# A change to a kernel

A Trainium2 kernel in Tile for eight cores. Each change is traced through the code before it is run; then its result is given, and at the end why.

## The reference

~~~python
import numpy as np
import jax
import jax.numpy as jnp
def _softmax(x, axis=-1):
    return jax.nn.softmax(x, axis=axis)
def _gelu(x):
    return jax.nn.gelu(x, approximate=True)
def _silu(x):
    return jax.nn.silu(x)
def _sigmoid(x):
    return jax.nn.sigmoid(x)
def _layernorm(x, axis=-1, eps=1e-05):
    m = jnp.mean(x, axis=axis, keepdims=True)
    v = jnp.var(x, axis=axis, keepdims=True)
    return (x - m) / jnp.sqrt(v + eps)
def _scatter_add(tgt, idx, src, axis=0):
    return tgt.at[idx].add(src)
def _segment_sum(src, seg, n):
    return jax.ops.segment_sum(src, seg, n)
kernel_name = 'mk_seq_preln_d1_jaxref_r8_7f64cf'
def setup_float32(seed: int=0):
    np.random.seed(seed)
    _w = jnp.asarray
    def _L0_attn_setup():
        import jax, jax.numpy as jnp
        import numpy as np
        B, S, D, H = (2, 256, 256, 16)
        HD = D // H
        def _alibi_slopes(num_heads):
            ratio = 2.0 ** (-8.0 / num_heads)
            return ratio ** jnp.arange(1, num_heads + 1, dtype=jnp.float32)
        key = jax.random.key(0)
        ks = jax.random.split(key, 9)
        sd = 1.0 / np.sqrt(D)
        inp = {'x': jax.random.normal(ks[0], (B, S, D), dtype=jnp.float32)}
        for i, name in enumerate(['Wq', 'Wk', 'Wv', 'Wo']):
            inp[name] = jax.random.normal(ks[1 + i], (D, D), dtype=jnp.float32) * sd
        for i, name in enumerate(['bq', 'bk', 'bv', 'bo']):
            inp[name] = jax.random.normal(ks[5 + i], (D,), dtype=jnp.float32) * 0.02
        return inp
    _L0_attn_in = _L0_attn_setup()
    def _L0_ffn_setup():
        import jax, jax.numpy as jnp
        import numpy as np
        EPS = 1e-08
        def _quantize(w):
            gamma = jnp.mean(jnp.abs(w))
            return jnp.clip(jnp.round(w / (gamma + EPS)), -1.0, 1.0)
        def _bitlinear(x, w):
            return jnp.matmul(x, _quantize(w).T)
        key = jax.random.key(0)
        k1, k2, k3, k4 = jax.random.split(key, 4)
        d, h = (256, 704)
        x = jax.random.normal(k1, (4, 256, d), dtype=jnp.float32)
        w1 = jax.random.normal(k2, (h, d), dtype=jnp.float32)
        w2 = jax.random.normal(k3, (h, d), dtype=jnp.float32)
        w3 = jax.random.normal(k4, (d, h), dtype=jnp.float32)
        return {'x': x, 'w1': w1, 'w2': w2, 'w3': w3}
    _L0_ffn_in = _L0_ffn_setup()
    _d = {'L0_attn_x': _L0_attn_in['x'], 'L0_attn_Wq': _L0_attn_in['Wq'], 'L0_attn_bq': _L0_attn_in['bq'], 'L0_attn_Wk': _L0_attn_in['Wk'], 'L0_attn_bk': _L0_attn_in['bk'], 'L0_attn_Wv': _L0_attn_in['Wv'], 'L0_attn_bv': _L0_attn_in['bv'], 'L0_attn_Wo': _L0_attn_in['Wo'], 'L0_attn_bo': _L0_attn_in['bo'], 'L0_ffn_w1': _L0_ffn_in['w1'], 'L0_ffn_w2': _L0_ffn_in['w2'], 'L0_ffn_w3': _L0_ffn_in['w3']}
    _x0 = _d['L0_attn_x']
    _d['L0_attn_x'] = jax.random.normal(jax.random.fold_in(jax.random.key(0), 1), (1, 2048, 256), dtype=_x0.dtype)
    del _x0
    return _d
def reference_float32(L0_attn_x, L0_attn_Wq, L0_attn_bq, L0_attn_Wk, L0_attn_bk, L0_attn_Wv, L0_attn_bv, L0_attn_Wo, L0_attn_bo, L0_ffn_w1, L0_ffn_w2, L0_ffn_w3):
    def _L0_attn_ref(x, Wq, bq, Wk, bk, Wv, bv, Wo, bo):
        import jax, jax.numpy as jnp
        import numpy as np
        B, S, D, H = (2, 256, 256, 16)
        HD = D // H
        def _alibi_slopes(num_heads):
            ratio = 2.0 ** (-8.0 / num_heads)
            return ratio ** jnp.arange(1, num_heads + 1, dtype=jnp.float32)
        b, s, d = x.shape
        def proj(W, bias):
            return (x @ W + bias).reshape(b, s, H, HD).transpose(0, 2, 1, 3)
        q, k, v = (proj(Wq, bq), proj(Wk, bk), proj(Wv, bv))
        scores = jnp.einsum('bhqd,bhkd->bhqk', q, k) / jnp.sqrt(jnp.float32(HD))
        distances = jnp.arange(1 - s, 1, dtype=jnp.float32)
        bias = _alibi_slopes(H)[None, :, None, None] * distances[None, None, None, :]
        scores = scores + bias
        causal = jnp.tril(jnp.ones((s, s), dtype=bool))[None, None]
        scores = jnp.where(causal, scores, jnp.finfo(scores.dtype).min)
        attn = jax.nn.softmax(scores, axis=-1)
        ctx = jnp.einsum('bhqk,bhkd->bhqd', attn, v)
        ctx = ctx.transpose(0, 2, 1, 3).reshape(b, s, d)
        return ctx @ Wo + bo
    def _L0_ffn_ref(x, w1, w2, w3):
        import jax, jax.numpy as jnp
        import numpy as np
        EPS = 1e-08
        def _quantize(w):
            gamma = jnp.mean(jnp.abs(w))
            return jnp.clip(jnp.round(w / (gamma + EPS)), -1.0, 1.0)
        def _bitlinear(x, w):
            return jnp.matmul(x, _quantize(w).T)
        x1 = _bitlinear(x, w1)
        x2 = _bitlinear(x, w2)
        hidden = jax.nn.sigmoid(x1) * x2
        return _bitlinear(hidden, w3)
    x = L0_attn_x
    x = x + _L0_attn_ref(_layernorm(x, axis=-1), L0_attn_Wq, L0_attn_bq, L0_attn_Wk, L0_attn_bk, L0_attn_Wv, L0_attn_bv, L0_attn_Wo, L0_attn_bo)
    x = x + _L0_ffn_ref(_layernorm(x, axis=-1), L0_ffn_w1, L0_ffn_w2, L0_ffn_w3)
    return x
_drawn_inputs = setup_float32
def setup_float32(seed=0):
    import zlib
    import numpy as np
    out = dict(_drawn_inputs(seed))
    spreads = {}
    factors = {'L0_attn_bq': 6.572, 'L0_attn_bk': 8.0}
    for name, (base, spread) in spreads.items():
        noise = np.random.default_rng([zlib.crc32(name.encode()), seed]).standard_normal(out[name].shape)
        drawn = base * np.exp(spread * noise) if base else spread * noise
        out[name] = jnp.asarray(drawn.astype(out[name].dtype))
    for name, factor in factors.items():
        out[name] = (out[name] * factor).astype(out[name].dtype)
    return out
def setup_inputs():
    return {k: jnp.asarray(v).astype(jnp.bfloat16) for k, v in setup_float32(0).items()}
def reference(**inputs):
    out = reference_float32(**{k: v.astype(jnp.float32) for k, v in inputs.items()})
    return jax.tree.map(lambda v: v.astype(jnp.bfloat16), out)
~~~

## The kernel

This version passes the check below. Parts that the changes do not touch are left out, as marked.

~~~python
import contextlib
import numpy as np
import ml_dtypes
import concourse.bass as bass
from concourse import mybir
BF = mybir.dt.bfloat16
F32 = mybir.dt.float32
I32 = mybir.dt.int32
ALU = mybir.AluOpType
ACTF = mybir.ActivationFunctionType
AX = mybir.AxisListType
S, D, H, HD = 2048, 256, 16, 16
NCH, CH = 4, 512
# ... lines 14 to 24 stand in the diff
GROUPS = [list(range(8))]
def input_shard_spec():
    return {}
def _split_bf16(v, n):
    out = []
    r = np.asarray(v, np.float64)
    for _ in range(n):
        a = r.astype(ml_dtypes.bfloat16)
        out.append(a)
        r = r - a.astype(np.float64)
    return out
def _tables():
    j = np.arange(S)
    aug = np.zeros((8, 2, 2, 32, S), ml_dtypes.bfloat16)
    for e in (16, 17):
        aug[:, 0, :, e] = 128 * (j // 128)
        aug[:, 0, :, e + 2] = j % 128
    aug[:, 0, :, 20:23] = 1.0
    for c in range(8):
        for h in range(2):
# ... lines 45 to 47 left out
            aug[c, 1, h, 16] = aug[c, 1, h, 18] = shi
            aug[c, 1, h, 17] = aug[c, 1, h, 19] = slo
            for k, part in enumerate(_split_bf16(-su * j - SHIFT, 3)):
                aug[c, 1, h, 20 + k] = part
    p = np.arange(128)
    tri = np.where(p[:, None] > p[None, :], -1e30, 0.0)
    return aug.reshape(8, 128, S), np.concatenate([np.eye(128), p[:, None] <= p[None, :], tri], 1).astype(ml_dtypes.bfloat16)
class _Task:
    __slots__ = ("eng", "dur", "deps", "fn", "prio", "alloc", "uses", "end", "idx")
class _Sched:
# ... lines 58 to 63 left out
    def add(self, eng, dur, fn, deps=(), prio=0.0, alloc=(), uses=()):
        t = _Task()
        t.eng, t.dur, t.fn, t.prio = eng, dur, fn, prio
        t.deps = [d if isinstance(d, tuple) else (d, None) for d in deps]
        t.alloc, t.uses, t.end, t.idx = list(alloc), [a[1] for a in alloc] + list(uses), None, len(self.tasks)
        for u in t.uses:
            self.users.setdefault(u, []).append(t)
        self.tasks.append(t)
        return t
# ... lines 73 to 94 left out
    def run(self):
        left = list(self.tasks)
        log = []
        while left:
# ... lines 99 to 104 left out
            eng = min(best, key=lambda k: min(e for e, _ in best[k]))
# ... lines 106 to 123 left out
def _layer_with_row_max(tc, ins, out, cst_d, srow_d):
# ... lines 125 to 127 left out
    with contextlib.ExitStack() as st:
        con = st.enter_context(tc.tile_pool(name="s_con", bufs=1))
        wk = st.enter_context(tc.tile_pool(name="s_wk", bufs=2))
        pbig = st.enter_context(tc.psum_pool(name="s_big", bufs=1))
        psm = st.enter_context(tc.psum_pool(name="s_sm", bufs=2))
        def ct(shape, dt, name):
            return con.tile(shape, dt, name=name)
# ... lines 135 to 137 left out
        ident, tri = cst[:, 0:128], cst[:, 128:256]
        ones = ct([128, 128], BF, "s_ones")
# ... lines 140 to 146 left out
        def layernorm(src, dst):
            stt = wk.tile([128, 6], F32, name="s_stt")
            mv = wk.tile([128, 2], F32, name="s_mv")
# ... lines 150 to 155 left out
        def transposed(src, dst):
            tp = psm.tile([128, 2, 128], BF, name="s_tp", tag="s")
# ... lines 158 to 166 left out
        with tc.For_i(0, H) as h:
# ... lines 168 to 195 left out
            for t in range(NT):
                n = 128 * (t + 1)
                sc = pbig.tile([128, S], F32, name="s_sc", tag="b")
# ... lines 199 to 207 left out
                pr = wk.tile([128, S], BF, name="s_pr")
                nc.scalar.activation(pr[:, 0:n], sc[:, 0:n], ACTF.Exp, bias=mx[:, 1:2])
                pT = wk.tile([128, S], BF, name="s_pT")
                for a in range(0, t + 1, 4):
                    m = min(4, t + 1 - a)
                    tp = psm.tile([128, 512], BF, name="s_tq", tag="s")
# ... lines 214 to 216 left out
                cx = psm.tile([128, 17], F32, name="s_cx", tag="s")
                for kb in range(t + 1):
                    nc.tensor.matmul(cx[:], lhsT=pT[:, 128 * kb:128 * kb + 128], rhs=v[:, kb], start=(kb == 0), stop=(kb == t))
                rz = wk.tile([128, 1], F32, name="s_rz")
                nc.vector.reciprocal(out=rz[:], in_=cx[:, 16:17])
                nc.vector.tensor_scalar(out=ctx[:, t, bass.ds(h * 16, 16)], in0=cx[:, 0:16], scalar1=rz[:], scalar2=None, op0=ALU.mult)
        wst = ct([128, 2, D], BF, "s_wo")
        nc.sync.dma_start(out=wst[:], in_=ins["L0_attn_Wo"].rearrange("(k p) d -> p k d", k=2))
        bo = ct([1, D], BF, "s_bo")
# ... lines 226 to 228 left out
        for i, n in enumerate(("w1", "w2", "w3")):
            P, A, B = (88, 8, D) if i < 2 else (128, 2, FF)
# ... lines 231 to 244 left out
            if i < 2:
                for a in range(8):
                    tp = psm.tile([128, 2, 88], BF, name="s_tw", tag="s")
# ... lines 248 to 250 left out
            else:
                for m in range(6):
                    pp = 128 if m < 5 else 64
                    tp = psm.tile([128, 2, 128], BF, name="s_t3", tag="s")
# ... lines 255 to 257 left out
        for t in range(NT):
# ... lines 259 to 262 left out
            po = psm.tile([128, D], F32, name="s_po", tag="s")
# ... lines 264 to 289 left out
def kernel(tc, ins, outs):
# ... lines 291 to 298 left out
    def own(ap):
        return ap[bass.ds(pid, 1)].squeeze(0)
# ... lines 301 to 303 left out
    with contextlib.ExitStack() as st:
        con = st.enter_context(tc.tile_pool(name="con", bufs=1))
        wk = st.enter_context(tc.tile_pool(name="wk", bufs=2))
        pP = st.enter_context(tc.tile_pool(name="pP", bufs=5))
        psc = st.enter_context(tc.psum_pool(name="psc", bufs=3))
        pctx = st.enter_context(tc.psum_pool(name="pctx", bufs=1))
        pm = st.enter_context(tc.psum_pool(name="pm", bufs=1))
        def ct(shape, dt, name):
            return con.tile(shape, dt, name=name)
        xg = [ct([128, 2, 512], BF, f"xg{c}") for c in range(2)]
        xg2 = ct([128, 2, 2, 512], BF, "xg2")
        gsum = ct([1, 8, 4], F32, "gsum")
        w12g = ct([128, 8, 2, 2, 88], BF, "w12g")
        w3g = ct([128, 8, 6, 32], BF, "w3g")
        gcnt = ct([1, 8, 4], F32, "gcnt")
        cA = ct([128, 2, 128], BF, "cA")
        cB = [ct([128, 2, 64], BF, f"cB{c}") for c in range(2)]
        oA = ct([128, 8, D], BF, "oA")
        oB = [ct([64, 8, D], BF, f"oB{c}") for c in range(2)]
        shared = [t[:] for t in [xg[1], xg2, gsum, w12g, w3g, gcnt, cA, oA] + cB + oB]
        st.enter_context(tc.manual_schedule())
        cc = st.enter_context(tc.collective(replica_groups=GROUPS, sems=12, shared_outs=shared))
        sem = dict(zip(("x1", "x2", "ws", "w", "c0", "c1", "c2", "c3", "oA", "oB0", "oB1", "g"), cc.sems))
# ... lines 327 to 381 stand in the diff
        ones = ct([128, 128], BF, "ones")
        nc.gpsimd.memset(ones[:], 1.0)
        onesf = ct([128, 128], F32, "onesf")
        nc.gpsimd.memset(onesf[:], 1.0)
        wab = ct([128, 4], F32, "wab")
        nc.gpsimd.memset(wab[:], 0.0)
        KQ = [ct([128, CH], BF, f"KQ{c}") for c in range(NCH)]
        KR = [ct([128, CH], BF, f"KR{c}") for c in range(NCH)]
        QR = [ct([128, CH], BF, f"QR{c}") for c in range(NCH)]
        bcol = ct([128, 1], F32, "bcol")
        xnTo = [ct([128, 2, 2, 64], BF, f"xnTo{a}") for a in range(2)]
        xnt = [ct([128, D], BF, f"xn{a}") for a in range(2)]
        stt = ct([128, 6, 6], F32, "stt")
        mv = ct([128, 6, 2], F32, "mv")
        rs = ct([128, 6, 2], F32, "rs")
        xnl = ct([128, 4, D], BF, "xnl")
        nmr = ct([128, 4], F32, "nmr")
        def stats(i, src):
            P = src.shape[0]
            nc.vector.bn_stats(out=stt[0:P, i], in_=src)
            nc.vector.bn_aggr(out=mv[0:P, i], in_=stt[0:P, i])
        def rstd(a, b):
            P = 64 if a == 4 else 128
            nc.vector.tensor_scalar(out=rs[0:P, a:b, 0], in0=mv[0:P, a:b, 1], scalar1=1e-5, scalar2=None, op0=ALU.add)
            nc.gpsimd.tensor_tensor(out=rs[0:P, a:b, 1], in0=rs[0:P, a:b, 0], in1=mhalf[0:P, 0:b - a], op=ALU.pow)
        def apply(eng, i, src, dst):
            P = dst.shape[0]
            eng.tensor_scalar(out=dst, in0=src, scalar1=mv[0:P, i, 0:1], scalar2=rs[0:P, i, 1:2], op0=ALU.subtract, op1=ALU.mult)
        def nm(a, b):
            nc.vector.scalar_tensor_tensor(out=nmr[:, a:b], in0=mv[:, a:b, 0], scalar=-1.0, in1=rs[:, a:b, 1], op0=ALU.mult, op1=ALU.mult)
        def act_apply(t):
            nc.scalar.activation(xnl[:, t], xl[:, t], ACTF.Identity, bias=nmr[:, t:t + 1], scale=rs[:, t, 1:2])
        pkA = psc.tile([128, CA], F32, name="pkA", tag="sc")
        pkB = pm.tile([128, CH - CA], F32, name="pkB", tag="m")
        def ln_first():
# ... lines 417 to 464 stand in the diff
        for i in range(NWARM):
            nc.tensor.matmul(warm[:], lhsT=zz[:, 0:128], rhs=zz[:], start=True, stop=True)
        ln_first()
        sch = _Sched(FREE0, {"sc": 3, "m": 1, "cx": 1, "pt": 6})
        pool_of = {"sc": (psc, "sc"), "m": (pm, "m"), "cx": (pctx, "cx")}
        add = sch.add
        V, T, A, PO, SP = nc.vector, nc.tensor, nc.scalar, nc.gpsimd, nc.sync
        tl = {}
        def ps(key, pool, shape, dt, name):
            p, tag = pool_of[pool]
            tl[key] = p.tile(shape, dt, name=name, tag=tag)
            return tl[key]
        def later(f, *a, **k):
            return lambda: f(*a, **k)
        def send(deps, prio, dst, src, name, inc, **pat):
            def fn():
                for d_, s_ in zip(dst, src):
                    cc.remote_dma_broadcast_einops(d_, s_, remote_sem=sem[name], **pat)
                cc.wait_inc(sem[name], inc, acquire=acq)
# ... lines 484 to 507 stand in the diff
            return wkq[:, k].rearrange("p a b c -> p (a b c)")
        def proj1(dep, prio):
            def aug0():
                a_ = ps("p1a", "sc", [128, CA], F32, "p1a")
                T.matmul(a_[:], lhsT=ident, rhs=aug[1][:, 0:CA], start=True, stop=False)
            def mk(k):
                if k == 0:
                    ps("p1b", "m", [128, CH - CA], F32, "p1b")
                T.matmul(tl["p1a"][:], lhsT=wk2(k), rhs=xnT(1, k)[:, 0:CA], start=False, stop=(k == 1))
                T.matmul(tl["p1b"][:], lhsT=wk2(k), rhs=xnT(1, k)[:, CA:CH], start=(k == 0), stop=(k == 1))
            t0 = add("PE", 0.15, aug0, [dep], prio, alloc=[("sc", "p1a")])
            t1 = add("PE", 0.43, later(mk, 0), [t0, dep], prio, alloc=[("m", "p1b")], uses=["p1a"])
            t2 = add("PE", 0.43, later(mk, 1), [t1], prio, uses=["p1a", "p1b"])
            r = []
            for dst, rr in ((KQ[1], slice(0, 64)), (QR[1], slice(64, 128))):
                r.append(add("ACT", 0.3, lambda dst=dst, rr=rr: A.activation(dst[0:64, 0:CA], tl["p1a"][rr], ACTF.Identity, bias=bcol[rr]), [t2], prio, uses=["p1a"]))
                r.append(add("DVE", 0.46, lambda dst=dst, rr=rr: V.scalar_tensor_tensor(out=dst[0:64, CA:CH], in0=tl["p1b"][rr], scalar=bcol[rr], in1=aug[1][rr, CA:CH], op0=ALU.add, op1=ALU.add), [t2], prio, uses=["p1b"]))
            QK[1] = r
            for dst, rr, q in ((QR[1], slice(64, 128), QR1), (KR[1], slice(0, 64), KR1)):
                q.append(add("ACT", 0.3, lambda dst=dst, rr=rr: A.activation(dst[64:128, 0:CA], tl["p1a"][rr], ACTF.Identity, bias=bcol[rr]), r, prio + 0.5, uses=["p1a"]))
                q.append(add("DVE", 0.46, lambda dst=dst, rr=rr: V.scalar_tensor_tensor(out=dst[64:128, CA:CH], in0=tl["p1b"][rr], scalar=bcol[rr], in1=aug[1][rr, CA:CH], op0=ALU.add, op1=ALU.add), r, prio + 0.5, uses=["p1b"]))
        def proj(c, dep, prio):
            key = f"kq{c}"
            def mk(k):
                if k == 0:
                    ps(key, "m", [128, 512], F32, "psm")
# ... lines 534 to 540 stand in the diff
            QK[c] = r
        def proj_v(c, deps, prio):
            key = f"v{c}"
            def mk():
                pv = ps(key, "m", [128, 4, 32], F32, "pv")
                for t in range(4):
                    for k in range(2):
                        T.matmul(pv[:, t], lhsT=xnT(c, k)[:, 128 * t:128 * t + 128], rhs=wst[:, 2, k], start=(k == 0), stop=(k == 1))
            t = add("PE", 0.25, mk, deps, prio, alloc=[("m", key)])
            VV[c] = add("DVE", 0.2, lambda: V.tensor_copy(out=vaug[c][:, :, :, 0:16], in_=tl[key][:].rearrange("p t (h e) -> p t h e", h=2)), [t], prio, uses=[key])
        glist = []
        for c in range(NCH):
            banks = [[(h, kb, 0)] for kb in range(4 * c) for h in range(2)]
# ... lines 554 to 557 left out
            for i, g in enumerate(gs):
                glist.append((c, g, i == 0, i == len(gs) - 1))
# ... lines 560 to 563 left out
        E_, AV_, M_, CTX, LASTS = {}, {}, {}, {}, []
        def scores(gis):
            for gi in gis:
                c, g, _, _ = glist[gi]
                ps(("s", gi), "sc", [128, 2, 512], F32, "sc")
            for gi in gis:
                c, g, _, _ = glist[gi]
                sc = tl["s", gi]
                for b, pieces in enumerate(g):
                    off = 0
                    for (h, kb, q0) in pieces:
# ... lines 575 to 578 left out
                        pr = slice(32 * rg, 32 * rg + 32)
# ... lines 580 to 590 left out
        def av(gi):
            c, g, first, last = glist[gi]
            if first:
                ps(("cx", c), "cx", [128, 4, 2, 32], F32, "cx")
            cx = tl["cx", c]
# ... lines 596 to 602 left out
        def attention(c):
# ... lines 604 to 610 left out
            for gp in gps:
# ... lines 612 to 617 left out
                pr = gp[0] - 2.0
# ... lines 619 to 633 left out
        def normalise(c, dep, gi):
            pr = PRN[c]
            rz = rzall[:, c]
# ... lines 637 to 639 left out
            if cs is not None:
                dep = add("DVE", 0.21, lambda: V.tensor_copy(out=cs[:], in_=tl["cx", c][:, :, :, 0:17]), [dep], gi - 3.0, uses=[("cx", c)])
            else:
                u = [("cx", c)]
            def src():
                return cs if cs is not None else tl["cx", c]
            t1 = add("DVE", 0.12, lambda: V.reciprocal(out=rz, in_=src()[:, :, :, 16:17]), [dep], pr, uses=u)
            t2 = add("DVE", 0.2, lambda: V.tensor_tensor(out=cn[:], in0=src()[:, :, :, 0:16], in1=rz.broadcast_to([128, 4, 2, 16]), op=ALU.mult), [t1], pr, uses=u)
            key = f"ct{c}"
            pool = "m" if c < NCH - 1 else "sc"
            def tr():
                tp = ps(key, pool, [32, 512], BF, "tpc")
                for t in range(4):
                    T.transpose(tp[:, t * 128:(t + 1) * 128], cn[:, t].rearrange("p h e -> p (h e)"), ident)
            t3 = add("PE", 0.4, tr, [t2], pr, alloc=[(pool, key)])
            t4 = add("DVE", 0.33, lambda: V.tensor_copy(out=cT[c][:], in_=tl[key][:]), [t3], pr, uses=[key])
            dst = cA[:, :, 64 * (1 - c):64 * (2 - c)] if c < 2 else cB[c - 2][:]
            def fn():
                for h in range(2):
                    cc.remote_dma_broadcast_einops(dst[:, h], cT[c][16 * h:16 * h + 16], remote_sem=sem[f"c{c}"], rearrange="R p (S f) -> S (R p) f")
                cc.wait_inc(sem[f"c{c}"], 32, acquire=[dst])
# ... lines 661 to 677 left out
        def ffn_weights():
            sums = []
            for d_, s_, du in ((wa12[:], w12s[0:88].rearrange("p i d -> p (i d)"), 0.2), (wa3[:], w3s[:], 0.25)):
                sums.append(add("DVE", du, later(V.tensor_scalar, out=d_.bitcast(I16), in0=s_.bitcast(I16), scalar1=0x7FFF, scalar2=None, op0=ALU.bitwise_and), [TF], 2.0))
# ... lines 682 to 690 left out
            t = add("DVE", 0.07, lambda: V.tensor_copy(out=wab[:, 0:3], in_=tl["pa"][:, 0:3]), [t], 3.5, uses=["pa"])
            t = add("PE", 0.1, lambda: T.matmul(ps("p1", "m", [1, 4], F32, "ps1")[:], lhsT=onesf[:, 0:1], rhs=wab[:], start=True, stop=True), [t], 5.0, alloc=[("m", "p1")])
            ws = ct([1, 4], F32, "ws")
            t = add("DVE", 0.07, lambda: V.tensor_copy(out=ws[:], in_=tl["p1"][:]), [t], 5.0, uses=["p1"])
            t = send([t], 5.0, [gsum[:]], [ws[:]], "ws", 16, repeat="R p f -> S p R f")
            t = add("DVE", 0.1, lambda: V.tensor_reduce(out=gsr[:], in_=gsum[:].rearrange("p r f -> p f r"), axis=AX.X, op=ALU.add), [(t, W)], 8.0)
            t = add("PE", 0.1, lambda: T.matmul(ps("p2", "m", [128, 4], F32, "ps2")[:], lhsT=onesf[0:1, :], rhs=gsr[:], start=True, stop=True), [t], 8.0, alloc=[("m", "p2")])
            t = add("DVE", 0.07, lambda: V.tensor_scalar(out=wth[:, 0:3], in0=tl["p2"][:, 0:3], scalar1=1.0 / (FF * D), scalar2=1e-8, op0=ALU.mult, op1=ALU.add), [t], 8.0, uses=["p2"])
            t0 = add("DVE", 0.07, lambda: V.tensor_scalar(out=wth[:, 3:6], in0=wth[:, 0:3], scalar1=-0.5, scalar2=None, op0=ALU.mult), [t], 8.0)
            t = add("DVE", 0.07, lambda: V.tensor_scalar(out=wth[:, 0:3], in0=wth[:, 0:3], scalar1=0.5, scalar2=None, op0=ALU.mult), [t0], 8.0)
            q = []
            for i, s_, t_, d_, P, da, db in ((2, w3s[:], tmp3[:], w3r[:], 32, 0.31, 0.86), (0, w12s[0:88, 0], tmp[:, 0], w12q[:, 0], 88, 0.2, 0.4), (1, w12s[0:88, 1], tmp[:, 1], w12q[:, 1], 88, 0.2, 0.4)):
                u = add("DVE", da, later(V.tensor_scalar, out=t_, in0=s_, scalar1=wth[0:P, 3 + i:4 + i], scalar2=None, op0=ALU.is_lt), [t], 9.0)
                q.append(add("DVE", db, later(V.scalar_tensor_tensor, out=d_, in0=s_, scalar=wth[0:P, i:i + 1], in1=t_, op0=ALU.is_gt, op1=ALU.subtract), [u], 9.0))
            pm_ = []
            for a, b, m in ((0, 80, 5), (80, 88, 1)):
                dv = w3q[:, 8 * a:8 * b].rearrange("p (m r e) -> p r m e", m=m, r=8)
                pm_.append(add("POOL", 0.7 if m == 5 else 0.13, later(PO.tensor_copy, out=dv, in_=w3r[:].rearrange("p (r h) -> p r h", r=8)[:, :, a:b].rearrange("p r (m e) -> p r m e", m=m)), [q[0]], 9.0))
            def tr():
                tp = ps("tpw", "m", [128, 2, 2, 88], BF, "tpw")
                for k in range(2):
                    for i in range(2):
                        T.transpose(tp[:, k, i], w12q[:, i, k * 128:(k + 1) * 128], ident[0:88, 0:88])
            t = add("PE", 0.3, tr, q[1:], 11.0, alloc=[("m", "tpw")])
            o1 = add("DVE", 0.25, lambda: V.tensor_copy(out=w12o[:], in_=tl["tpw"][:]), [t], 11.0, uses=["tpw"])
            def tr3():
                tp = ps("tpv", "m", [128, 6, 32], BF, "tpv")
                for m in range(6):
                    n = 16 if m < 5 else 8
                    T.transpose(tp[0:8 * n, m], w3q[:, 128 * m:128 * m + 8 * n], ident[0:32, 0:32])
# ... lines 721 to 723 left out
            t = add("PE", 0.25, tr3, pm_, 12.0, alloc=[("m", "tpv")])
            o2 = add("DVE", 0.25, ev3, [t], 12.0, uses=["tpv"])
            def snd():
                cc.remote_dma_broadcast_einops(w12g[:].rearrange("p s k i h -> p s (k i h)"), w12o[:].rearrange("p k i h -> p (k i h)"), remote_sem=sem["w"], repeat="R p f -> S p R f")
                cc.remote_dma_broadcast_einops(w3g[:].rearrange("p s m d -> p s (m d)"), w3o[:].rearrange("p m d -> p (m d)"), remote_sem=sem["w"], repeat="R p f -> S p R f")
                cc.wait_inc(sem["w"], 32, acquire=[w12g[:], w3g[:]])
            t = add("POOL", 0.6, snd, [o1, o2], 12.0)
            loc = []
            for i in range(2):
                for k in range(2):
                    loc.append(add("POOL", 0.76, later(PO.tensor_copy, out=w12T[:, k, i, 0:640].rearrange("p (m r e) -> p r m e", m=5, r=8), in_=w12g[:, :, k, i, 0:80].rearrange("p r (m e) -> p r m e", m=5)), [(t, W + 0.5)], 17.0))
                    loc.append(add("POOL", 0.1, later(PO.tensor_copy, out=w12T[:, k, i, 640:704].rearrange("p (r e) -> p r e", r=8), in_=w12g[:, :, k, i, 80:88]), [(t, W + 0.5)], 17.0))
            WG["T"], WG["g"] = loc, (t, W + 0.5)
        xbA = ct([128, D], F32, "xbA")
# ... lines 738 to 755 stand in the diff
            y = ct([P, D], F32, "y" + nm)
            stt = ct([P, 6], F32, "st" + nm)
            mv = ct([P, 2], F32, "mv" + nm)
            sm = ct([P, 2], F32, "sm" + nm)
            xn2 = ct([P, D], BF, "xn2" + nm)
            x2T = ct([128, 2, P], BF, "x2T" + nm)
            th = ct([128, 6, P], F32, "th" + nm)
            hd = ct([128, 6, P], BF, "hd" + nm)
            ob = ct([P, D], BF, "ob" + nm)
            pr = iter(prs)
            p = next(pr)
            def k(x):
                return x + nm
            def wo_(h):
                if h == 0:
                    ps(k("po"), pl[0], [P, D], F32, "po")
                T.matmul(tl[k("po")][:], lhsT=cl[:, h], rhs=wo[:, h], start=(h == 0), stop=(h == 1))
            if not tail:
                t = add("PE", 0.22, later(wo_, 0), ctx + XB, p, alloc=[(pl[0], k("po"))])
                t = add("PE", 0.22, later(wo_, 1), [t], p, uses=[k("po")])
                ty = add("DVE", 0.34, lambda: V.tensor_tensor(out=y[:], in0=tl[k("po")][:], in1=xb, op=ALU.add), [t], p, uses=[k("po")])
                y_ = lambda: y[:]
                yu = []
# ... lines 779 to 791 stand in the diff
                yu = [k("po")]
            t = add("DVE", 0.34, lambda: V.bn_stats(out=stt[:], in_=y_()), [ty], p, uses=yu)
            t = add("DVE", 0.07, later(V.bn_aggr, out=mv[:], in_=stt[:]), [t], p)
            t = add("DVE", 0.07, later(V.tensor_scalar, out=sm[:, 0:1], in0=mv[:, 1:2], scalar1=1e-5, scalar2=None, op0=ALU.add), [t], p)
            t = add("POOL", 0.45, later(PO.tensor_tensor, out=sm[:, 1:2], in0=sm[:, 0:1], in1=mhalf[0:P, 0:1], op=ALU.pow), [t], p - 20)
            t = add("DVE", 0.32, lambda: V.tensor_scalar(out=xn2[:], in0=y_(), scalar1=mv[:, 0:1], scalar2=sm[:, 1:2], op0=ALU.subtract, op1=ALU.mult), [t], p, uses=yu)
            ycp = [add("ACT", 0.45, lambda: A.activation(y[:], tl[k("po")][:], ACTF.Identity), [t], p, uses=yu)] if tail else []
            p = next(pr)
            def tr():
                tp = ps(k("t2"), pl[1], [128, 2, P], BF, "tp2")
                for kk in range(2):
                    T.transpose(tp[:, kk], xn2[:, kk * 128:(kk + 1) * 128], ident[0:P, 0:P])
            t = add("PE", 0.22 * f32, tr, [t], p, alloc=[(pl[1], k("t2"))])
            tx = add("DVE", 0.2, lambda: V.tensor_copy(out=x2T[:], in_=tl[k("t2")][:]), [t], p, uses=[k("t2")])
            def parts(ms):
                full = [m for m in ms if m < 5]
                r = [(128, slice(full[0], full[-1] + 1), slice(0, len(full)))]
                if 5 in ms:
                    r.append((64, slice(5, 6), slice(len(full), len(full) + 1)))
                return r
            hds = []
            for ms in (((0, 1, 2), (3, 4, 5)) if P == 128 else (tuple(range(6)),)):
                for i in range(2):
                    p = next(pr)
                    key = k(f"f{i}{ms[0]}")
                    pool = pl[2 + i]
                    def mm(j, i=i, ms=ms, key=key, pool=pool):
# ... lines 819 to 831 left out
                    else:
                        def gate(ms=ms, key=key):
                            for (pp, a, b) in parts(ms):
                                V.scalar_tensor_tensor(out=hd[0:pp, a], in0=th[0:pp, a], scalar=1.0, in1=tl[key][0:pp, b], op0=ALU.add, op1=ALU.mult)
                        hds.append(add("DVE", 0.5, gate, [t, tt], p, uses=[key]))
            p = next(pr)
            def o_(m):
                if m == 0:
                    ps(k("p2"), pl[4], [P, D], F32, "p2")
                pp = 128 if m < 5 else 64
                T.matmul(tl[k("p2")][:], lhsT=hd[0:pp, m], rhs=w3g[0:pp, :, m], start=(m == 0), stop=(m == 5))
            for m in range(6):
                t = add("PE", 0.22, later(o_, m), hds + [WG["g"]] if m == 0 else [t], p, alloc=[(pl[4], k("p2"))] if m == 0 else (), uses=[] if m == 0 else [k("p2")])
            t = add("DVE", 0.34, lambda: V.scalar_tensor_tensor(out=ob[:], in0=tl[k("p2")][:], scalar=0.5, in1=y[:], op0=ALU.mult, op1=ALU.add), [t] + ycp, p, uses=[k("p2")])
            t = send([t], p, [oall[:]], [ob[:]], osem, 16, repeat="R p f -> S p R f")
            for c, a in stores:
                add("SP", 0.4, later(SP.dma_start, out=out[c * CH:(c + 1) * CH, :].rearrange("(r p) d -> p r d", r=8), in_=oall[a:a + 64]), [(t, W)], 100.0)
        gok = ct([128, 2, 8 * NCH], F32, "gok")
        gsm = ct([128, 4], F32, "gsm")
        gout = ct([1, 4], F32, "gout")
        gt = ct([1, 1], F32, "gt")
        nc.gpsimd.memset(gsm[:], 0.0)
        def guard(pr):
            rzf = rzall[:].rearrange("p c t h o -> p (c t h o)")
            t = add("DVE", 0.08, later(V.tensor_scalar, out=gok[:, 0], in0=rzf, scalar1=1e-30, scalar2=None, op0=ALU.is_ge), [CTX[c, "rz"] for c in range(NCH)], pr)
            t = add("DVE", 0.08, later(V.scalar_tensor_tensor, out=gok[:, 1], in0=rzf, scalar=1e30, in1=gok[:, 0], op0=ALU.is_le, op1=ALU.mult), [t], pr)
            t = add("DVE", 0.08, later(V.tensor_reduce, out=gsm[:, 0:1], in_=gok[:, 1], axis=AX.X, op=ALU.add), [t], pr)
            t = add("PE", 0.1, lambda: T.matmul(ps("psg", "sc", [1, 4], F32, "psg")[:], lhsT=onesf[:, 0:1], rhs=gsm[:], start=True, stop=True), [t], pr, alloc=[("sc", "psg")])
            t = add("DVE", 0.08, lambda: V.tensor_copy(out=gout[:], in_=tl["psg"][:]), [t], pr, uses=["psg"])
# ... lines 861 to 887 stand in the diff
    with tc.If(bad == 1):
        _layer_with_row_max(tc, ins, out, cst_d, srow_d)
    keep.close()
~~~

## The check

Each version is built for the chip and then run in the instruction-level simulator with its race detector on. The run must end, and the outputs must be finite and agree with the reference within bounds. A version can fail by a data race, a semaphore race, a deadlock, NaN or inf, wrong values, a read of memory that it has not written, or a refusal by the build. The simulator fills memory that was never written with NaN and refuses most reads of bytes that still belong to an earlier tile. Tile gives a tile its slot at its first write; tiles of one tag take their slots in the order in which the code first writes them, while other ready work may be reordered; a deadlock over slots is found when the kernel is built. The race detector takes semaphore waits and drains, with what follows from them, as order. Queue order serves between TensorE's matmuls and transposes, except in the row-tile case below; on another engine it does not order a compute instruction's write after an earlier compute instruction's read, whatever the distance. It also counts as data races, when nothing orders them, two engines on one PSUM bank and 32-partition quadrant, reads included; two matmuls from different row tiles of one tiling mode into one bank and quadrant; and two Pool instructions in which different Q7 cores both read or both write the same 16 partitions, the cores being counted from each operand's start partition. A wait on an engine's compute instruction covers its earlier compute instructions. Most reads of SBUF or PSUM bytes last written under another tensor's name are refused, padding included.

## Change 1, to the kernel above

~~~diff
--- before.py
+++ after.py
@@ -14,11 +14,10 @@
 FF = 704
 CA = 192
 NWARM = 14
-FREE0 = {"PE": 16.9, "ACT": 17.6, "DVE": 18.0, "POOL": 17.0, "SP": 17.0}
-TQ0 = 18.0
-TW = 19.0
-TX = 18.4
-TF = 18.0
+FREE0 = {"PE": 17.0, "ACT": 17.3, "DVE": 18.0, "POOL": 18.2, "SP": 17.0}
+TQ0 = 17.6
+TX, TX2 = 17.0, 20.4
+TF = 19.0
 SD, TD, AD = 0.54, 0.11, 0.31
 PRN = (5.0, 11.0, 22.0, -50.0)
 SHIFT = 40.0
@@ -327,55 +326,46 @@
         xo = [ct([128, D], BF, f"xo{a}") for a in range(2)]
         xown = own(x.rearrange("(c s p) d -> s c p d", s=8, p=64))
         xl = ct([128, 4, D], BF, "xl")
-        for t, eng in ((0, nc.sync), (2, nc.scalar)):
-            eng.dma_start(out=xl[:, t:t + 2], in_=x[128 * t:128 * t + 256].rearrange("(t p) d -> p t d", p=128))
-        nc.scalar.preload_act_table_set("exp_and_others")
         wst = ct([128, 3, 2, 32], BF, "wst")
         wsrc = [own(ins[n].rearrange("(k p) (s e) -> s p k e", p=128, s=8)) for n in ("L0_attn_Wq", "L0_attn_Wk", "L0_attn_Wv")]
         cst = ct([128, 256], BF, "cst")
         ident = cst[:, 0:128]
         keep01 = cst[:, 128:256]
-        bst = ct([1, 2, 32], BF, "bst")
+        bcb = ct([128, 1], BF, "bcb")
         aug = [ct([128, CH], BF, f"aug{c}") for c in range(NCH)]
         asrc = own(aug_d)
+        w12s = ct([128, 2, D], BF, "w12s")
+        w3s = ct([32, FF], BF, "w3s")
+        wo = ct([128, 2, D], BF, "wo")
+        bvt = ct([128, 2], BF, "bvt")
+        bo = ct([1, D], BF, "bo")
+        xB = ct([64, 2, D], BF, "xB")
         def load_aug(c):
             nc.sync.dma_start(out=aug[c][:], in_=asrc[:, c * CH:(c + 1) * CH])
-        w12s = ct([128, 2, D], BF, "w12s")
-        w3s = ct([32, FF], BF, "w3s")
-        nc.scalar.dma_start(out=xo[0][0:64], in_=xown[1])
+        for t, eng in ((0, nc.sync), (2, nc.scalar)):
+            eng.dma_start(out=xl[:, t:t + 2], in_=x[128 * t:128 * t + 256].rearrange("(t p) d -> p t d", p=128))
+        nc.sync.dma_start(out=xo[0][0:64], in_=xown[1])
+        nc.scalar.preload_act_table_set("exp_and_others")
         nc.scalar.dma_start(out=cst[:], in_=cst_d[:, 0:256])
         nc.sync.dma_start(out=wst[:, 1], in_=wsrc[1])
         nc.sync.dma_start(out=wst[:, 0], in_=wsrc[0])
-        for q, n in enumerate(("L0_attn_bq", "L0_attn_bk")):
-            nc.sync.dma_start(out=bst[:, q], in_=own(ins[n].rearrange("(s o e) -> s o e", s=8, o=1)))
         load_aug(0)
+        for q, n in enumerate(("L0_attn_bk", "L0_attn_bq")):
+            src = own(ins[n].rearrange("(s h e o) -> s h e o", s=8, h=2, o=1))
+            for h in range(2):
+                (nc.sync if q else nc.scalar).dma_start(out=bcb[64 * q + 32 * h:64 * q + 32 * h + 16], in_=src[h])
         for c2 in range(2):
             nc.sync.dma_start(out=xo[1][64 * c2:64 * c2 + 64], in_=xown[2 + c2])
         nc.sync.dma_start(out=wst[:, 2], in_=wsrc[2])
         load_aug(1)
-        wo = ct([128, 2, D], BF, "wo")
-        for h in range(2):
-            nc.sync.dma_start(out=wo[:, h], in_=ins["L0_attn_Wo"].rearrange("(r h e) d -> h r e d", r=8, h=2)[h])
-        bvt = ct([128, 2], BF, "bvt")
-        for h in range(2):
-            nc.sync.dma_start(out=bvt[:, h:h + 1], in_=ins["L0_attn_bv"].rearrange("(r h e o) -> h r e o", r=8, h=2, o=1)[h])
-        bo = ct([1, D], BF, "bo")
-        nc.sync.dma_start(out=bo[:], in_=ins["L0_attn_bo"].rearrange("(o d) -> o d", o=1))
-        load_aug(2)
-        nc.sync.dma_start(out=xo[0][64:128], in_=xown[0])
-        load_aug(3)
-        xB = ct([64, 2, D], BF, "xB")
-        for c2 in range(2):
-            nc.sync.dma_start(out=xB[:, c2], in_=xown[2 + c2])
-        for i, n in enumerate(("L0_ffn_w1", "L0_ffn_w2")):
-            nc.gpsimd.dma_start(out=w12s[0:88, i], in_=own(ins[n].rearrange("(s p) d -> s p d", s=8)))
-        nc.gpsimd.dma_start(out=w3s[:], in_=own(ins["L0_ffn_w3"].rearrange("(s p) f -> s p f", s=8)))
         mhalf = ct([128, 2], F32, "mhalf")
         nc.gpsimd.memset(mhalf[:], -0.5)
         wkq = ct([128, 2, 2, 2, 32], BF, "wkq")
         nc.gpsimd.memset(wkq[:], 0.0)
-        brow = ct([1, 2, 2, 32], BF, "brow")
-        nc.gpsimd.memset(brow[:], 0.0)
+        bscl = ct([128, 1], F32, "bscl")
+        nc.gpsimd.memset(bscl[0:64], 1.0)
+        nc.gpsimd.memset(bscl[64:128], 0.25)
+        nc.gpsimd.memset(bcb[:], 0.0)
         vaug = [ct([128, 4, 2, 17], BF, f"vaug{c}") for c in range(NCH)]
         for c in range(NCH):
             nc.gpsimd.memset(vaug[c][:], 1.0)
@@ -417,48 +407,53 @@
             stats(0, xl[:, 0])
             stats(1, xl[:, 1])
             rstd(0, 2)
+            stats(4, xo[0][0:64])
+            rstd(4, 5)
             stats(2, xl[:, 2])
-            stats(3, xl[:, 3])
             nm(0, 2)
-            rstd(2, 4)
             act_apply(0)
             act_apply(1)
-            stats(4, xo[0][0:64])
-            rstd(4, 5)
+            stats(3, xl[:, 3])
+            rstd(2, 4)
+            apply(nc.vector, 4, xo[0][0:64], xnt[0][0:64])
+            tp = pctx.tile([128, 2, 192], BF, name="tp", tag="cx")
+            for k in range(2):
+                nc.tensor.transpose(tp[:, k, 0:64], xnt[0][0:64, k * 128:(k + 1) * 128], ident[0:64, 0:64])
             for i, q, f in ((0, 1, 1.0), (1, 0, 0.25)):
-                nc.gpsimd.tensor_scalar(out=wkq[:, :, i, :, 0:16], in0=wst[:, q].rearrange("p k (h e) -> p k h e", h=2), scalar1=f, scalar2=None, op0=ALU.mult)
+                nc.vector.tensor_scalar(out=wkq[:, :, i, :, 0:16], in0=wst[:, q].rearrange("p k (h e) -> p k h e", h=2), scalar1=f, scalar2=None, op0=ALU.mult)
+            nc.vector.tensor_copy(out=xnTo[0][:, 1], in_=tp[:, :, 0:64])
+            cc.remote_dma_broadcast_einops(xg[1][:], xnTo[0][:, 1], remote_sem=sem["x1"], repeat="R p k f -> S p k (R f)")
+            cc.wait_inc(sem["x1"], 16, acquire=[xg[1][:]])
+            for i, n in enumerate(("L0_ffn_w1", "L0_ffn_w2")):
+                nc.gpsimd.dma_start(out=w12s[0:88, i], in_=own(ins[n].rearrange("(s p) d -> s p d", s=8)))
+            nc.gpsimd.dma_start(out=w3s[:], in_=own(ins["L0_ffn_w3"].rearrange("(s p) f -> s p f", s=8)))
             apply(nc.vector, 2, xl[:, 2], xnl[:, 2])
             apply(nc.vector, 3, xl[:, 3], xnl[:, 3])
-            for i, q, f in ((0, 1, 1.0), (1, 0, 0.25)):
-                nc.gpsimd.tensor_scalar(out=brow[:, i, :, 0:16], in0=bst[:, q].rearrange("p (h e) -> p h e", h=2), scalar1=f, scalar2=None, op0=ALU.mult)
-            apply(nc.vector, 4, xo[0][0:64], xnt[0][0:64])
             tps = [psc.tile([128, 512], BF, name=f"tpx{k}", tag="sc") for k in range(2)]
             for k in range(2):
                 for t in range(4):
                     nc.tensor.transpose(tps[k][:, t * 128:(t + 1) * 128], xnl[:, t, k * 128:(k + 1) * 128], ident)
-            tp = pctx.tile([128, 2, 64], BF, name="tp", tag="cx")
-            for k in range(2):
-                nc.tensor.transpose(tp[:, k], xnt[0][0:64, k * 128:(k + 1) * 128], ident[0:64, 0:64])
-            for k in range(2):
-                nc.vector.tensor_copy(out=xg[0][:, k], in_=tps[k][:])
-            nc.vector.tensor_copy(out=xnTo[0][:, 1], in_=tp[:])
-            cc.remote_dma_broadcast_einops(xg[1][:], xnTo[0][:, 1], remote_sem=sem["x1"], repeat="R p k f -> S p k (R f)")
-            cc.wait_inc(sem["x1"], 16, acquire=[xg[1][:]])
+            nc.vector.tensor_copy(out=xg[0][:, 0], in_=tps[0][:])
+            nc.scalar.copy(out=xg[0][:, 1], in_=tps[1][:])
             for pk, a, b in ((pkA, 0, CA), (pkB, CA, CH)):
                 nc.tensor.matmul(pk[:], lhsT=ident, rhs=aug[0][:, a:b], start=True, stop=False)
-            bias_cols()
+            nc.vector.tensor_tensor(out=bcol[:], in0=bcb[:], in1=bscl[:], op=ALU.mult)
             for k in range(2):
                 for pk, a, b in ((pkA, 0, CA), (pkB, CA, CH)):
                     nc.tensor.matmul(pk[:], lhsT=wkq[:, k].rearrange("p a b c -> p (a b c)"), rhs=xnT(0, k)[:, a:b], start=False, stop=(k == 1))
+            stats(5, xo[1][:])
+            rstd(5, 6)
             for dst, r in ((KQ[0], slice(0, 64)), (QR[0], slice(64, 128))):
                 nc.scalar.activation(dst[0:64, 0:CA], pkA[r], ACTF.Identity, bias=bcol[r])
                 nc.vector.tensor_scalar(out=dst[0:64, CA:CH], in0=pkB[r], scalar1=bcol[r], scalar2=None, op0=ALU.add)
+            apply(nc.vector, 5, xo[1][:], xnt[1][:])
+            for k in range(2):
+                nc.tensor.transpose(tp[:, k, 64:192], xnt[1][:, k * 128:(k + 1) * 128], ident)
+            nc.vector.tensor_copy(out=xnTo[1][:].rearrange("p c k r -> p k c r"), in_=tp[:, :, 64:192].rearrange("p k (c r) -> p k c r", c=2))
+            cc.remote_dma_broadcast_einops(xg2[:].rearrange("p c k r -> p (c k) r"), xnTo[1][:].rearrange("p c k r -> p (c k) r"), remote_sem=sem["x2"], repeat="R p k f -> S p k (R f)")
+            cc.wait_inc(sem["x2"], 16, acquire=[xg2[:]])
         def xnT(c, k):
             return xg[c][:, k] if c < 2 else xg2[:, c - 2, k]
-        def bias_cols():
-            pb = pctx.tile([128, 1], F32, name="pb", tag="cx")
-            nc.tensor.matmul(pb[:], lhsT=brow[:].rearrange("p a b c -> p (a b c)"), rhs=ones[0:1, 0:1], start=True, stop=True)
-            nc.vector.tensor_copy(out=bcol[:], in_=pb[:])
         zz = ct([128, 512], BF, "zz")
         nc.vector.memset(zz[:], 0.0)
         warm = pctx.tile([128, 512], F32, name="warm", tag="cx")
@@ -484,24 +479,6 @@
             acq = [d_ for d_ in dst]
             return add("POOL", 0.3 * len(dst), fn, deps, prio)
         W = 2.1
-        def ln_send(a, dep, prio):
-            P = (64, 128)[a]
-            key = f"xs{a}"
-            def tr():
-                tp = ps(key, "m", [128, 2, P], BF, "tp")
-                for k in range(2):
-                    T.transpose(tp[:, k], xnt[a][0:P, k * 128:(k + 1) * 128], ident[0:P, 0:P])
-            def ev():
-                tp = tl[key]
-                if a == 0:
-                    V.tensor_copy(out=xnTo[0][:, 1], in_=tp[:])
-                else:
-                    V.tensor_copy(out=xnTo[1][:].rearrange("p c k r -> p k c r"), in_=tp[:].rearrange("p k (c r) -> p k c r", c=2))
-            t = add("PE", 0.2, tr, [dep], prio, alloc=[("m", key)])
-            e = add("DVE", 0.2, ev, [t], prio, uses=[key])
-            if a == 0:
-                return send([e], prio, [xg[1][:]], [xnTo[0][:, 1]], "x1", 16, repeat="R p k f -> S p k (R f)")
-            return send([e], prio, [xg2[:].rearrange("p c k r -> p (c k) r")], [xnTo[1][:].rearrange("p c k r -> p (c k) r")], "x2", 16, repeat="R p k f -> S p k (R f)")
         QK, VV, KRT, QR1, KR1 = {}, {}, [], [], []
         QK[0] = [TQ0]
         def wk2(k):
@@ -534,7 +511,7 @@
                 T.matmul(tl[key][:], lhsT=wk2(k), rhs=xnT(c, k), start=(k == 0), stop=(k == 1))
             t1 = add("PE", 0.43, later(mk, 0), [dep], prio, alloc=[("m", key)])
             t2 = add("PE", 0.43, later(mk, 1), [t1], prio, uses=[key])
-            e = add("DVE", 0.66, lambda: V.scalar_tensor_tensor(out=KQ[c][:], in0=tl[key][:], scalar=bcol[:], in1=aug[c][:], op0=ALU.add, op1=ALU.add), [t2], prio, uses=[key])
+            e = add("DVE", 0.66, lambda: V.scalar_tensor_tensor(out=KQ[c][:], in0=tl[key][:], scalar=bcol[:], in1=aug[c][:], op0=ALU.add, op1=ALU.add), [t2, LD[f"aug{c}"]], prio, uses=[key])
             r = []
             for dst, src in ((QR[c][0:64], KQ[c][64:128]), (QR[c][64:128], KQ[c][64:128]), (KR[c][64:128], KQ[c][0:64])):
                 r.append((add("SP", 0.55, later(SP.dma_start, out=dst, in_=src), [e], prio), 1.9))
@@ -738,18 +715,23 @@
         xbB = ct([64, 2, D], F32, "xbB")
         XB, BVB = [], []
         bvb = ct([128, 2, 128], BF, "bvb")
+        xhl = ct([128, D], BF, "xhl")
+        ii = ct([128, 64], BF, "ii")
         def resid(pr):
-            b = [add("DVE", 0.16, later(V.tensor_scalar, out=bvb[:, h], in0=ones[:], scalar1=bvt[:, h:h + 1], scalar2=None, op0=ALU.mult), [TW], pr) for h in range(2)]
-            BVB.extend(b)
+            b = [add("DVE", 0.16, later(V.tensor_scalar, out=bvb[:, h], in0=ones[:], scalar1=bvt[:, h:h + 1], scalar2=None, op0=ALU.mult), [LD[f"bv{h}"]], pr) for h in range(2)]
             def mk(h):
                 if h == 0:
                     ps("pbb", "m", [128, D], F32, "pbb")
                 T.matmul(tl["pbb"][:], lhsT=(bvb[:, 0], bvb[:, 1], ones[0:1, :])[h], rhs=(wo[:, 0], wo[:, 1], bo[:])[h], start=(h == 0), stop=(h == 2))
             for h in range(3):
-                t = add("PE", 0.22, later(mk, h), b if h == 0 else [t], pr, alloc=[("m", "pbb")] if h == 0 else (), uses=["pbb"])
-            XB.append(add("DVE", 0.34, lambda: V.tensor_tensor(out=xbA[:], in0=xo[0][:], in1=tl["pbb"][:], op=ALU.add), [t], pr, uses=["pbb"]))
-            for c in range(1):
-                XB.append(add("DVE", 0.34, lambda c=c: V.tensor_tensor(out=xbB[:, c], in0=xB[:, c], in1=tl["pbb"][0:64], op=ALU.add), [t], pr, uses=["pbb"]))
+                t = add("PE", 0.22, later(mk, h), b + [LD["wo0"], LD["wo1"], LD["bo"]] if h == 0 else [t], pr, alloc=[("m", "pbb")] if h == 0 else (), uses=["pbb"])
+            XB.append(add("DVE", 0.34, lambda: V.tensor_tensor(out=xbA[:], in0=xo[0][:], in1=tl["pbb"][:], op=ALU.add), [t, LD["xo"]], pr, uses=["pbb"]))
+            for c in range(2):
+                XB.append(add("DVE", 0.34, lambda c=c: V.tensor_tensor(out=xbB[:, c], in0=xB[:, c], in1=tl["pbb"][0:64], op=ALU.add), [t, LD[f"xB{c}"]], pr, uses=["pbb"]))
+            h1 = add("DVE", 0.2, later(V.tensor_copy, out=xhl[0:64], in_=xbB[:, 1]), XB[-1:], pr + 5)
+            BVB.append(add("DVE", 0.34, later(V.tensor_tensor, out=xhl[64:128], in0=xbB[:, 1], in1=xhl[0:64], op=ALU.subtract), [h1], pr + 5))
+            BVB.append(add("DVE", 0.08, later(V.tensor_copy, out=ii[0:64], in_=ident[0:64, 0:64]), [0.0], pr + 5))
+            BVB.append(add("DVE", 0.08, later(V.tensor_copy, out=ii[64:128], in_=ident[64:128, 64:128]), [0.0], pr + 5))
         def ffn(P, cl, ctx, xb, oall, osem, stores, prs, pl, tail=False):
             nm = osem
             f32 = P / 128
@@ -779,13 +761,10 @@
             else:
                 def pre():
                     po = ps(k("po"), pl[0], [P, D], F32, "po")
-                    T.matmul(po[:], lhsT=ident[0:P, 0:P], rhs=xb, start=True, stop=False)
-                    for h in range(2):
-                        T.matmul(po[:], lhsT=bvb[:, h, 0:P], rhs=wo[:, h], start=False, stop=False)
-                    T.matmul(po[:], lhsT=ones[0:1, 0:P], rhs=bo[:], start=False, stop=False)
+                    T.matmul(po[:], lhsT=ii[:], rhs=xhl[:], start=True, stop=False)
                 def wot(h):
                     T.matmul(tl[k("po")][:], lhsT=cl[:, h], rhs=wo[:, h], start=False, stop=(h == 1))
-                t = add("PE", 0.6, pre, BVB + [CTX[3, "rz"]], p + 10, alloc=[(pl[0], k("po"))])
+                t = add("PE", 0.22, pre, BVB + [CTX[3, "rz"]], p + 10, alloc=[(pl[0], k("po"))])
                 for h in range(2):
                     ty = t = add("PE", 0.15, later(wot, h), [t] + ctx, p, uses=[k("po")])
                 y_ = lambda: tl[k("po")][:]
@@ -861,27 +840,31 @@
             t = send([t], pr, [gcnt[:]], [gout[:]], "g", 16, repeat="R p f -> S p R f")
             t = add("DVE", 0.08, lambda: V.tensor_reduce(out=gt[:], in_=gcnt[:, :, 0], axis=AX.X, op=ALU.add), [(t, W)], pr)
             add("DVE", 0.08, later(V.tensor_scalar, out=flag[:], in0=gt[:], scalar1=float(8 * 128 * 8 * NCH), scalar2=None, op0=ALU.is_lt), [t], pr)
+        wosrc = ins["L0_attn_Wo"].rearrange("(r h e) d -> h r e d", r=8, h=2)
+        bvsrc = ins["L0_attn_bv"].rearrange("(r h e o) -> h r e o", r=8, h=2, o=1)
         proj_v(0, [TQ0], 0.5)
         proj1(TX, -1.5)
-        d5 = [add("DVE", 0.34, later(V.bn_stats, out=stt[:, 5], in_=xo[1][:]), [0.0], -1.2)]
-        d5.append(add("DVE", 0.07, later(V.bn_aggr, out=mv[:, 5], in_=stt[:, 5]), d5[-1:], -1.2))
-        d5.append(add("DVE", 0.07, later(V.tensor_scalar, out=rs[:, 5, 0:1], in0=mv[:, 5, 1:2], scalar1=1e-5, scalar2=None, op0=ALU.add), d5[-1:], -1.2))
-        d5.append(add("POOL", 0.45, later(PO.tensor_tensor, out=rs[:, 5, 1:2], in0=rs[:, 5, 0:1], in1=mhalf[:, 0:1], op=ALU.pow), d5[-1:], -1.2))
-        d5.append(add("DVE", 0.27, later(apply, V, 5, xo[1][:], xnt[1][:]), d5[-1:], 0.0))
-        x2 = ln_send(1, d5[-1], -1.0)
+        LD = {}
+        for key, fn in (("wo0", later(SP.dma_start, out=wo[:, 0], in_=wosrc[0])), ("wo1", later(SP.dma_start, out=wo[:, 1], in_=wosrc[1])),
+                        ("bv0", later(SP.dma_start, out=bvt[:, 0:1], in_=bvsrc[0])), ("bv1", later(SP.dma_start, out=bvt[:, 1:2], in_=bvsrc[1])),
+                        ("bo", later(SP.dma_start, out=bo[:], in_=ins["L0_attn_bo"].rearrange("(o d) -> o d", o=1))),
+                        ("aug2", later(load_aug, 2)), ("aug3", later(load_aug, 3)),
+                        ("xo", later(SP.dma_start, out=xo[0][64:128], in_=xown[0])),
+                        ("xB0", later(SP.dma_start, out=xB[:, 0], in_=xown[2])), ("xB1", later(SP.dma_start, out=xB[:, 1], in_=xown[3]))):
+            LD[key] = (add("SP", 0.55, fn, [0.0], 1.0 + 0.01 * len(LD)), 2.0)
         ffn_weights()
         proj_v(1, [TX], 4.0)
-        proj(2, (x2, W), 2.0)
-        proj_v(2, [(x2, W)], 9.5)
+        proj(2, TX2, 2.0)
+        proj_v(2, [TX2], 9.5)
         resid(1.0)
-        proj(3, (x2, W), 7.0)
-        proj_v(3, [(x2, W)], 17.0)
+        proj(3, TX2, 7.0)
+        proj_v(3, [TX2], 17.0)
         KRT.append((add("SP", 0.55, later(SP.dma_start, out=KR[0][64:128], in_=KQ[0][0:64]), list(QK[0]), 0.0), 1.9))
         for c in range(NCH):
             attention(c)
         ffn(128, cA, [CTX[0], CTX[1]], xbA[:], oA, "oA", ((1, 0), (0, 64)), (16.0, 18.0, 20.0, 21.0, 22.0, 23.0, 25.0), ("m", "m", "m", "m", "m"))
-        ffn(64, cB[0], [CTX[2]], xbB[:, 0], oB[0], "oB0", ((2, 0),), (26.0, 28.0, 30.0, 32.0, 34.0), ("m", "m", "m", "m", "m"))
-        ffn(64, cB[1], [CTX[3]], xB[:, 1], oB[1], "oB1", ((3, 0),), (-50.0,) * 5, ("cx", "sc", "sc", "sc", "sc"), True)
+        ffn(64, cB[0], [CTX[2]], xbB[:, 0], oB[0], "oB0", ((2, 0),), (24.0, 26.0, 34.0, 34.0, 34.0), ("m", "m", "m", "m", "m"))
+        ffn(64, cB[1], [CTX[3]], None, oB[1], "oB1", ((3, 0),), (-50.0,) * 5, ("cx", "sc", "sc", "sc", "sc"), True)
         guard(-10.0)
         sch.run()
     bad = nc.values_load(flag[:], min_val=0, max_val=1)
~~~

### Trace

1. The diff, in order.
   - Constants: FREE0 is changed; TQ0 and TX move, TX2 appears and TW goes.
   - Loads: `bst` [1,2,32] becomes `bcb` [128,1]. wo, bvt, bo, aug2/3, xo[0][64:128] and xB leave the prologue; the FFN weight loads move into `ln_first`.
   - Memsets: `brow` goes; `bscl` and a memset of `bcb` come.
   - `ln_first`: chunk 1 is sent early. The x2 transpose and send come in, with `tp` [128,2,192] on tag cx. `bias_cols` and `pb` go; bcol becomes bcb*bscl.
   - `ln_send` goes; `proj` gains LD["aug.."].
   - `resid` gains `xhl`, `ii` and LD deps; the tail `pre` becomes one matmul.
   - The end adds the LD loads as SP tasks, swaps x2 for TX2, and changes priorities.

2. PSUM tile `tp`. Per partition it takes 2*192*2 = 768 bytes, within one 2 KiB bank. Tag cx has one slot: `warm`, then `tp`, then the context tile. Could the second use collide with the first? The first transposes write `tp[:, k, 0:64]`, DVE copies them out, then PE writes `tp[:, k, 64:192]`. Both are one tile of one tensor, so the dependency on the DVE read is tracked and PE waits. Both transposes start at partition 0. Element offset 64 is byte 128, and 192+64 = 256 is byte 512, so pairs of 2-byte elements fall in aligned words. Removing `pb` only shortens the cx sequence. This closes.

3. The x2 send. `stats(5, xo[1][:])` reads 128 partitions, loaded by two DMAs of 64 for c2 = 0 and 1. `rstd(5, 6)` takes P = 128 and writes rs[:, 5]. `apply` fills xnt[1], two transposes give [128,2,128], and the copy views it as p k c r with c=2, r=64, matching xnTo[1]. The send increments sem x2 and `cc.wait_inc(sem["x2"], 16, acquire=[xg2[:]])` covers the reads, as the removed `send` did with 16. Could Pool stop for ever at the x1 wait, ahead of the pow for row 5? The x1 send precedes that wait in the same code on every core and needs only row 4. The increments can therefore arrive.

4. Late loads. `LD` is filled before `proj(2,...)`, `resid` and `proj(3,...)`, so no key is missing when the tasks are built. Readers: aug2 and aug3 by `proj`, which has LD[f"aug{c}"]; wo0, wo1 and bo by the `mk` matmuls of `resid`, the first of which has all three loads as dependencies, and wo again by the matmuls of `ffn`, which come behind XB or BVB; bvt by LD["bv0"] and LD["bv1"]; xo by LD["xo"]; xB0 and xB1 by the two adds. Each write is thus emitted ahead of its read in the scheduler's dependencies, and tile tracking supplies the semaphore.

5. The tail. Is `xhl` fully written before `pre`? Rows 0-63 are the bf16 of xbB[:,1]; rows 64-127 are xbB[:,1] minus that, both inputs starting at partition 0. `ii` stacks two 64x64 identities, the second from ident[64:128, 64:128]. `lhsT=ii[:]` has K=128, M=64, so `po` receives high plus low, near fp32 accuracy of x + bias. BVB holds the subtract, which follows the copy, and both ii copies. `xbB[:, 1]` is now written since the loop runs over range(2). Passing `None` as xb is harmless: xb is used only in the branch that is not tail. This closes.

6. `bscl`: memset [0:64] to 1.0 and [64:128] to 0.25. Rows 0-63 belong to bk and 64-127 to bq, since q=0 is `L0_attn_bk`. The old factors were 1.0 on index 0 (bk) and 0.25 on index 1 (bq). These agree. The two Pool memsets write disjoint bytes.

7. `bcb`, who writes it last? In the load section:
   `dma_start(out=bcb[64 * q + 32 * h:64 * q + 32 * h + 16], in_=src[h])`.
   Trips: q=0,h=0 writes rows 0-15; q=0,h=1 rows 32-47; q=1,h=0 rows 64-79; q=1,h=1 rows 96-111. Sources are [16,1], matching. Rows 16-31 and their like need zeros. Further down, after these DMAs in code order, comes
   `nc.gpsimd.memset(bcb[:], 0.0)`.
   It covers all 128 rows, including the 64 just loaded.

8. Does anything make the memset run first? Dependencies are recorded in the order the code issues accesses. The DMAs come first, so the memset is a write after a write and is made to wait for the four loads. That removes a race, but it fixes the order loads, then zero. No second load of `bcb` is printed in the diff; the only later access there is `nc.vector.tensor_tensor(out=bcol[:], in0=bcb[:], in1=bscl[:], op=ALU.mult)`. In the old code the zero fill was on `brow`, with the scaled bias written into it afterwards; the new order is the reverse.

9. Consequence: bcol = 0*1.0 and 0*0.25 = 0 in every row. KQ, KR and QR for all chunks take zero bias through `bias=bcol[r]`, `scalar1=bcol[r]` and `scalar=bcol`. No NaN arises, since zeros are written data.

10. Is the loss visible? The bk term, q·bk, is constant along a softmax row and cancels. The bq term, bq·k, varies with the key. bq has spread 0.02*6.572 = 0.13; with 16 elements and k of spread about 1, the dot is about 0.53, and after the 1/4 scale about 0.13 in the logit. Attention weights shift by roughly 13 percent each, random per key. That changes the context and then passes through the second layernorm and the FFN, whose ternary weights over 256 and 704 inputs give large outputs. The change is systematic rather than rounding. The exact bound is not printed, which leaves some room.

11. Ranking. The riskiest other places, the reuse of `tp` and the x2 wait, close by tile tracking and by the increment of 16. The memset after the loads holds on every schedule and yields finite values lacking the query bias. The forecast is finite but wrong outputs, with a small chance that the bounds forgive the loss.

Verdict before the run: it gives wrong values (chance of passing: 7 in 100).

### Result

The version gave wrong values.

~~~text
AssertionError: relative error 5.813591e-02 > 2e-2
assert 0.05813591262154118 < 0.02
~~~

## Trying a fix

Steps 7 to 9 found this fault: `nc.gpsimd.memset(bcb[:], 0.0)` follows the four bias loads, so `bcol` is zero. The lost query bias accounts for the relative error of 5.813591e-02 against 2e-2. The repair must zero `bcb` before its loads, keeping the padding rows zero.

~~~diff
--- before.py
+++ after.py
@@ -333,4 +333,5 @@
         keep01 = cst[:, 128:256]
         bcb = ct([128, 1], BF, "bcb")
+        nc.gpsimd.memset(bcb[:], 0.0)
         aug = [ct([128, CH], BF, f"aug{c}") for c in range(NCH)]
         asrc = own(aug_d)
@@ -366,5 +367,4 @@
         nc.gpsimd.memset(bscl[0:64], 1.0)
         nc.gpsimd.memset(bscl[64:128], 0.25)
-        nc.gpsimd.memset(bcb[:], 0.0)
         vaug = [ct([128, 4, 2, 17], BF, f"vaug{c}") for c in range(NCH)]
         for c in range(NCH):
~~~

The memset now comes before the four loads in code order, and each load waits for it. Rows 0-15, 32-47, 64-79 and 96-111 keep their biases, and the other rows stay zero. The scalar and sync queues gain a wait on Pool, but Pool has nothing to wait for from them there, so no cycle arises. The tile keeps its size. The remaining risk is a second numerical fault hidden under the first. Chance of passing: 92 in 100.

The patched version passed the check.

The run confirms that the place of the memset was the fault and that no other fault fails the check; the patched version was not run on a chip. The four bias loads, and what the scalar and sync queues hold behind them, now wait for one Pool memset. Nothing of the change is undone.

## Why change 1 failed

The deciding rule is that Tile keeps two overlapping writes of one tile in code order, which comes from its dependency tracking (write after write). Before the change, `brow` was zeroed first and the scaled bias was written into it afterwards, while the loads went to `bst`, which had no zero fill. A chip would be harmed as well: the zeroing is in the ordered program, whatever the timing (not run).

The trace in hindsight. The forecast was right. Steps 7 and 8 decided it: the zero fill stands after the loads, and tracking makes that order certain.

Step 3 is false in "Could Pool stop for ever at the x1 wait": by default `cc.wait_inc` executes nothing and holds no engine; later accesses of `acquire=` buffers wait. Its count of 16 is right, eight senders adding 2 each.

Step 10's numbers recompute: 0.02*6.572 = 0.131, times sqrt(16) is 0.53, a quarter of it 0.13. Its k spread of about 1 was assumed, and its doubt about the bound is settled by the result. The accesses cleared in steps 2 to 6 also stand in the patched version, which passed.

To carry over. When a change loads data straight into a padded tile where it used to be computed into a zeroed one, check that a zero fill which covers loaded rows stands before the loads in code order; dependency tracking will otherwise faithfully erase the data. A fill of the padding rows alone may stand on either side.
